# A change to a kernel

A Trainium2 kernel in raw Bass for eight cores. Each change is traced through the code before it is run; then its result is given, and at the end why.

## The inputs

From the reference program:

~~~python
kernel_name = 'mk_prb_d1_jaxref_2048_5a4065'
def setup_inputs(seed: int = 0):
    np.random.seed(seed)
    _w = jnp.asarray
    def _L0_attn_setup():
        import jax, jax.numpy as jnp
        import numpy as np
        NUM_HEADS = 16
        LN_EPS = 1e-05
        def _rope(x):
            S, D = (x.shape[-2], x.shape[-1])
            rot = D // 2
            inv_freq = 1.0 / 10000.0 ** (jnp.arange(0, rot, 2, dtype=jnp.float32) / rot)
            ang = jnp.arange(S, dtype=jnp.float32)[:, None] * inv_freq[None, :]
            ang = jnp.repeat(ang, 2, axis=-1)
            cos, sin = (jnp.cos(ang), jnp.sin(ang))
            xr, xp = (x[..., :rot], x[..., rot:])
            x1, x2 = (xr[..., 0::2], xr[..., 1::2])
            rot_half = jnp.stack((-x2, x1), axis=-1).reshape(xr.shape)
            xr = xr * cos + rot_half * sin
            return jnp.concatenate([xr, xp], axis=-1)
        key = jax.random.key(seed)
        k1, k2, k3 = jax.random.split(key, 3)
        B, S, D = (4, 2048, 2048)
        X = jax.random.normal(k1, (B, S, D), dtype=jnp.float32)
        ln_w = jnp.ones((D,), dtype=jnp.float32)
        ln_b = jnp.zeros((D,), dtype=jnp.float32)
        W_in = jax.random.normal(k2, (D, 3 * D), dtype=jnp.float32) * 0.02
        W_out = jax.random.normal(k3, (D, D), dtype=jnp.float32) * 0.02
        return {'X': X, 'ln_w': ln_w, 'ln_b': ln_b, 'W_in': W_in, 'W_out': W_out}
    _L0_attn_in = _L0_attn_setup()
    def _L0_ffn_setup():
        import jax, jax.numpy as jnp
        import numpy as np
        ZERO_POINT = 128.0
        def _dequant(wq, scale):
            return (wq.astype(jnp.float32) - ZERO_POINT) * scale[:, None]
        key = jax.random.key(seed)
        ks = jax.random.split(key, 7)
        H, I = (2048, 8192)
        B, S = (2, 2048)
        hidden_state = jax.random.normal(ks[0], (B, S, H), dtype=jnp.float32)
        gate_w = jax.random.randint(ks[1], (I, H), 0, 256, dtype=jnp.int32)
        up_w = jax.random.randint(ks[2], (I, H), 0, 256, dtype=jnp.int32)
        down_w = jax.random.randint(ks[3], (H, I), 0, 256, dtype=jnp.int32)
        gate_scale = jax.random.uniform(ks[4], (I,), dtype=jnp.float32) * 0.02
        up_scale = jax.random.uniform(ks[5], (I,), dtype=jnp.float32) * 0.02
        down_scale = jax.random.uniform(ks[6], (H,), dtype=jnp.float32) * 0.02
        return {'hidden_state': hidden_state, 'gate_w': gate_w, 'gate_scale': gate_scale, 'up_w': up_w, 'up_scale': up_scale, 'down_w': down_w, 'down_scale': down_scale}
    _L0_ffn_in = _L0_ffn_setup()
    _d = {
        "L0_attn_X": _L0_attn_in["X"],
        "L0_attn_ln_w": _L0_attn_in["ln_w"],
        "L0_attn_ln_b": _L0_attn_in["ln_b"],
        "L0_attn_W_in": _L0_attn_in["W_in"],
        "L0_attn_W_out": _L0_attn_in["W_out"],
        "L0_ffn_gate_w": _L0_ffn_in["gate_w"],
        "L0_ffn_gate_scale": _L0_ffn_in["gate_scale"],
        "L0_ffn_up_w": _L0_ffn_in["up_w"],
        "L0_ffn_up_scale": _L0_ffn_in["up_scale"],
        "L0_ffn_down_w": _L0_ffn_in["down_w"],
        "L0_ffn_down_scale": _L0_ffn_in["down_scale"],
    }
    _x0 = _d["L0_attn_X"]
    _d["L0_attn_X"] = jax.random.normal(jax.random.fold_in(jax.random.key(seed), 1), (4, 2048, 2048), dtype=_x0.dtype)
    del _x0
    return _d
~~~

## The kernel

This version passes the check below. Parts that the changes do not touch are left out, as marked.

~~~python
import math
from contextlib import ExitStack
import numpy as np
import ml_dtypes
import concourse.bass as bass
import concourse.mybir as mybir
from concourse.bass_utils import run_bass_kernel_spmd
F32 = mybir.dt.float32
BF16 = mybir.dt.bfloat16
AF = mybir.ActivationFunctionType
ALU = mybir.AluOpType
AX = mybir.AxisListType
BF = ml_dtypes.bfloat16
B, S, D, NH, DH, II = 4, 2048, 2048, 16, 128, 8192
ND = D // 128
NT = S // 128
NTO = 8
NI = II // 128
NJ = 64
SCALE = 1.0 / math.sqrt(DH)
EPS = 1e-5
# ... lines 22 to 31 left out
PLACE = [{t: i for i, t in enumerate(ts)} for ts in TILES]
TURNS = [[t for t in ts if t[0][1:] == "R"] for ts in TILES]
DEN_STEP = [5] * 7 + [7]
def plan_of(p):
    work = []
    for i, (kind, t) in enumerate(TILES[p]):
        work += [(0.5 if kind == "V" else 1.0, ("mm", i, c)) for c in range(ND)]
        if kind[1:] == "P":
            work.append((0.0, ("turn", i // 2)))
    total, done, steps = sum(w for w, _ in work), 0.0, [[] for _ in range(64)]
    for w, item in work:
        step = min(63, int(64 * done / total))
        steps[step].append(item)
# ... lines 45 to 49 left out
FILL = [[] for _ in range(64)]
_ORDER = ([(_k, _h) for _k in (0, 1) for _h in range(12)] + [(_k, _h) for _k in (0, 1) for _h in (12, 13)]
          + [(_k, _h) for _k in range(2, 8) for _h in range(14)])
for _i, _item in enumerate(_ORDER):
    FILL[2 + _i * 61 // len(_ORDER)].append(_item)
LATE = [8, 9, 10, 11, 0, 12, 1, 2, 13, 3, 4, 14, 5, 6, 15, 7] + list(range(16, 32))
WHOLE = [sum(_t >= 8 for _t in LATE[:_i + 1]) for _i in range(32)]
BEGUN = [_i + 1 - WHOLE[_i] for _i in range(32)]
PRODUCTS = [(1, 4), (3, 0), (0, 3), (4, 2), (2, 1), (5, 5), (6, 6)]
CASTS = [[[] for _ in range(64)] for _ in range(7)]
for _g in range(7):
    for _q in range(8):
        CASTS[_g][1 + 2 * _q].append(("w", 24 * (_g + 1) + 16 + _q))
        if _g < 6:
            CASTS[_g][17 + 2 * _q].append(("w", 24 * (_g + 2) + _q))
            CASTS[_g][41 + 2 * _q].append(("w", 24 * (_g + 2) + 8 + _q))
    for _q in range(10 if _g < 6 else 4):
        CASTS[_g][44 + 2 * _q].append(("o", 10 * _g + _q))
PARTS = [("w", _n) for _n in range(40)] + [_part for _steps in CASTS for _step in _steps for _part in _step]
RING = {_part: _i for _i, _part in enumerate(PARTS)}
# ... lines 70 to 72 left out
COMING = list(range(13)) + [15, 13, 14]
ORD = [COMING.index(_t) for _t in range(16)]
BY_SCALAR, BY_POOL = [(3, 4), (5, 5), (7, 7), (7, 8)], [(0, 1), (3, 3), (4, 5), (8, 8)]
LAST = [3, 3, 3, 2]
BY_VECTOR = [(1, 3, 5, 7), (0, 1, 3, 5, 7, 9, 11, 13), (1, 4, 7, 10, 13), (1, 4, 7, 10, 13)]
# ... lines 78 to 83 stand in the diff
        d = {}
        def din(name, shape, dtype):
            d[name] = nc.dram_tensor(name, shape, dtype, kind="ExternalInput").ap()
        din("xb", [S, D], F32)
        din("wip", [24, 128, 4096], F32)
# ... lines 89 to 95 stand in the diff
        din("lnbc", [128, ND], F32)
        din("gscp", [128, NI], F32)
        din("uscp", [128, NI], F32)
        din("dsp", [4, 128, 512], F32)
        din("idf", [128, 128], F32)
        d["out"] = nc.dram_tensor("out", [NTO * 128, D], F32, kind="ExternalOutput").ap()
        d["xns"] = nc.dram_tensor("xns", [1024, D], BF16, kind="Internal").ap()
        d["accs"] = nc.dram_tensor("accs", [NTO * 128, D], F32, kind="Internal").ap()
        d["wobs"] = nc.dram_tensor("wobs", [4, 128, 8192], BF16, kind="Internal").ap()
        d["hs"] = nc.dram_tensor("hs", [14, 128, 2048], BF16, kind="Internal").ap()
        d["ctxs"] = nc.dram_tensor("ctxs", [NH, 128, 1024], BF16, kind="Internal").ap()
        self.d = d
        def at(name, shape, dtype, offset):
            return nc.alloc_sbuf_tensor_at(name, shape, dtype, offset=offset)
# ... lines 110 to 114 left out
        self.nmr = at("nmr_sb", [128, NT], F32, c + 2880)
        self.r1p = at("r1p", [128, NT], F32, c + 2944)
# ... lines 117 to 157 left out
        self.xt = [at(f"xt{t}", [128, D], F32, o) for t, o in enumerate(xt_at)]
        self.y = [at(f"y{i}", [128, D], BF16, o) for i, o in enumerate((124672, 202496, 218880, 222976))]
        self.ctxf = at("ctxf", [128, NH * 1024], BF16, a)
        self.early = [at(f"early{i}", [128, 512], F32, a + 32768 + 2048 * i) for i in range(8)]
# ... lines 162 to 168 stand in the diff
        self.su = at("su", [128, 2048], F32, 149248)
# ... lines 170 to 184 stand in the diff
        self.pst = b[2:6]
        self.psc = b[2:4]
        self.pcx = b[4:6]
        self.pm2 = b[6]
        self.pmi = b[7]
        self.po = b[0:4]
        sem = lambda name: st.enter_context(nc.semaphore(name))
# ... lines 192 to 198 left out
        self.s_vself = sem("s_vself")
# ... lines 200 to 241 left out
        self.s_r1p = sem("s_r1p")
# ... lines 243 to 247 left out
        self.s_pr = sem("s_pr")
        self.s_m = sem("s_m")
        self.s_sn = sem("s_sn")
        self.s_c = sem("s_c")
        self.s_f = sem("s_f")
# ... lines 253 to 268 stand in the diff
        return 28 * p + PLACE[p][tile] + 1
    def sync(self, e):
        d = self.d
        self.load_x(e, 0)
        for i, (name, dst) in enumerate([("lnwc", self.lnw), ("lnbc", self.lnb), ("idf", self.idf)]):
            e.dma_start(out=dst[:, :], in_=d[name][:, :]).then_inc(self.s_const[i], 16)
# ... lines 275 to 319 left out
        for i, (name, dst) in enumerate([("gscp", self.gsc), ("uscp", self.usc)]):
            e.dma_start(out=dst[:, :], in_=d[name][:, :]).then_inc(self.s_const[3 + i], 16)
# ... lines 322 to 359 left out
        self.load_job(e, 0)
        e.wait_ge(self.s_bc, 5)
        self.load_job(e, 1)
        e.wait_ge(self.s_po, 16)
        self.load_wob(e, 3)
        for j in range(2, NJ):
# ... lines 366 to 392 stand in the diff
        for q in range(8):
            self.load_wpart(e, 8 * j + q)
    def load_wpart(self, e, n):
        self.load_part(e, ("w", n))
    def load_part(self, e, part):
        i, (kind, n) = RING[part], part
        if i >= 4:
            before = PARTS[i - 4]
            if before[0] == "w":
                e.wait_ge(self.s_wc, before[1] + 1)
            else:
                self.store_part(e, before)
        src = (self.d["wip"][n // 8, :, n % 8 * 512:(n % 8 + 1) * 512] if kind == "w"
               else self.d["wop"][n // 16, :, n % 16 * 512:(n % 16 + 1) * 512])
        e.dma_start(out=self.wf32[i % 4][:, :], in_=src).then_inc(self.s_wl[i % 4], 16)
# ... lines 408 to 412 left out
    def load_turns(self, e, t):
        for name, dst in (("cosp", self.cos), ("sinp", self.sin)):
            e.dma_start(out=dst[:, t * 512:(t + 1) * 512], in_=self.d[name][:, t * 512:(t + 1) * 512]
# ... lines 416 to 432 left out
    def load_rows(self, e, dst, f, t):
        e.dma_start_transpose(out=dst[:, :, :],
                              in_=self.d["xns"][t * 512:(t + 1) * 512, f * 1024:(f + 1) * 1024]
                              ).then_inc(self.s_xl, 16)
    def load_wob(self, e, fg):
        for q in range(2):
            e.wait_ge(self.s_ws[q], 16 * 8 * (fg + 1))
        e.dma_start(out=self.wob[fg][:, :], in_=self.d["wobs"][fg, :, :]).then_inc(self.s_wob[fg], 16)
# ... lines 441 to 456 stand in the diff
        self.out_tensor(e)
        self.gate_tensor(e)
        self.down_tensor(e)
    def first_tensor(self, e):
        e.wait_ge(self.s_const[2], 16)
        e.wait_ge(self.s_bs, 2)
        for _ in range(40):
# ... lines 464 to 643 left out
    def out_tensor(self, e):
# ... lines 645 to 656 left out
        for i in range(4, 32):
# ... lines 658 to 663 left out
            first = 14 if LATE[i] < 8 else 0
            for h in range(first, NH):
                self.outproj(e, i, h, first)
    def outproj(self, e, i, h, first):
        fg, tb = LATE[i] // NTO, LATE[i] % NTO
        m = e.matmul(self.po[i % 4][:, :], self.ctxf[:, h * 1024 + tb * 128:h * 1024 + (tb + 1) * 128],
                     self.wob[fg][:, h * 512:(h + 1) * 512], start=(h == first), stop=(h == NH - 1))
        if h == NH - 1:
            m.then_inc(self.s_po, 1)
    def gate_tensor(self, e):
        e.wait_ge(self.s_bc, 5)
        for j in range(NJ):
            e.wait_ge(self.s_pr, j + 1)
            for i, (w, b) in enumerate(PRODUCTS):
                n = 7 * j + i
                if n >= 8:
                    self.taken_tensor(e, n - 8)
                elif n < 4:
                    e.wait_ge(self.s_poe, WHOLE[28 + n])
                for c in range(8):
                    m = e.matmul(self.bank[n % 8][:, :], self.wc[j % 2][:, w * 1024 + c * 128:w * 1024 + (c + 1) * 128],
                                 self.bc[b][:, c, :], start=(c == 0), stop=(c == 7))
                m.then_inc(self.s_m, 1)
    def taken_tensor(self, e, n):
        j, i = n // 7, n % 7
        if i in (0, 2, 5, 6):
            e.wait_ge(self.s_sn, 4 * j + {0: 1, 2: 2, 5: 3, 6: 4}[i])
# ... lines 691 to 722 stand in the diff
    def vector(self, e):
        for dst, val in ((self.halves, 0.0), (self.ones_f, 1.0), (self.eps_c, EPS),
                         (self.eps2_c, EPS * EPS)):
            e.memset(dst[:, :], val).then_inc(self.s_vconst, 1)
# ... lines 727 to 735 left out
    def first_vector(self, e):
# ... lines 737 to 746 left out
        e.tensor_scalar(self.xt[7][:, :], self.xt[7][:, :], self.ngm[:, 7:8], self.sc[:, 7:8], ALU.add, ALU.mult
# ... lines 748 to 782 left out
    def stats_vector(self, e, t):
# ... lines 784 to 793 left out
        e.tensor_scalar(self.ngm[:, t:t + 1], self.mv[:, t, 0:1], -1.0, None, ALU.mult).then_inc(self.s_ng, 1)
    def odd_vector(self, e, k, cs):
        for c in cs:
            n = 16 * k + c
            e.wait_ge(self.s_tr, n + 1)
            e.tensor_scalar(self.xn2[k][:, c * 512:(c + 1) * 512], self.pst[n % 4][:, :], self.lnw[:, c:c + 1],
                            self.lnb[:, c:c + 1], ALU.mult, ALU.add).then_inc(self.s_td, 1)
    def turn_vector(self, e, p, r):
# ... lines 802 to 812 left out
        dst, size = (self.q2[p % 2], 1024) if kind[0] == "Q" else (self.k2[p % 2], 2048)
# ... lines 814 to 826 left out
    def bound_vector(self, e, p):
# ... lines 828 to 830 left out
        e.wait_ge(self.s_vself, self.nv)
        self.vmark(e.tensor_add(self.qm[:, :], self.qm[:, :], self.km[:, :]))
        e.wait_ge(self.s_vself, self.nv)
# ... lines 834 to 862 left out
    def sum_vector(self, e, u, part):
# ... lines 864 to 874 left out
        if part == 2:
            e.wait_ge(self.s_sm, 3 * u + 3)
            self.vmark(e.tensor_add(t[:, 0:1024], t[:, 0:1024], t[:, 1024:2048]))
            e.wait_ge(self.s_vself, self.nv)
# ... lines 879 to 881 left out
    def scale_vector(self, e, u):
# ... lines 883 to 889 left out
        if g < 7:
            if g >= 2:
                e.wait_ge(self.s_cd[h % 2], 16 * (g - 1))
            dst, o = self.ctx[g % 2], h % 2 * 1024 + qg * 512
        else:
            dst, o = self.ctxf, h * 1024 + qg * 512
        e.tensor_mul(dst[:, o:o + 512], self.pcx[u % 2][:, :], self.rb[:, :]).then_inc(self.s_cx, 1)
    def out_vector(self, e):
# ... lines 898 to 907 left out
        e.tensor_scalar(self.r1p[:, 0:NTO], self.rstd[:, 0:NTO], 1.0, None, ALU.add)
        e.tensor_mul(self.nmr[:, 0:NTO], self.ngm[:, 0:NTO], self.rstd[:, 0:NTO]).then_inc(self.s_r1p, 1)
        e.wait_ge(self.s_po, 24)
        self.prep_first(e, 0)
        self.prep_second(e, 0)
    def rows_of_products(self, e, lo, hi):
        e.wait_ge(self.s_xl, 64)
        x1t, x2u, x1u, x2t = self.bc[0], self.bc[1], self.x1u, self.x2t
        for dst, one, two, op in ((2, x1t, x2u, ALU.add), (3, x1u, x2u, ALU.subtract), (4, x2t, x1t, ALU.subtract),
                                  (5, x1t, x1u, ALU.add), (6, x2t, x2u, ALU.add))[lo:hi]:
            e.tensor_tensor(self.bc[dst][:, :, :], one[:, :, :], two[:, :, :], op).then_inc(self.s_bc, 1)
# ... lines 919 to 934 stand in the diff
        e.tensor_add(wc[:, 2048:4096], wr[:, 0:2048], wc[:, 0:2048])
    def prep_second(self, e, j):
        wr, wc = self.wr[j % 2], self.wc[j % 2]
        e.tensor_add(wc[:, 4096:5120], wc[:, 0:1024], wc[:, 1024:2048])
        e.tensor_tensor(wc[:, 5120:6144], wr[:, 1024:2048], wc[:, 0:1024], ALU.subtract)
        e.tensor_tensor(wc[:, 6144:7168], wr[:, 0:1024], wc[:, 1024:2048], ALU.subtract).then_inc(self.s_pr, 1)
    def gate_vector(self, e):
        for j in range(NJ):
            p = j // 2
# ... lines 944 to 950 stand in the diff
                e.wait_ge(self.s_h, 2 * p if j % 2 else 2 * p - 2)
            e.tensor_add(c2t, b[:, :], self.sd[:, :]).then_inc(self.s_c, 1)
            if j + 1 < NJ:
                self.prep_second(e, j + 1)
            e.wait_ge(self.s_sn, 4 * j + 2)
            e.wait_ge(self.s_m, 7 * j + 4)
            e.tensor_add(c2u, a[:, :], self.scg[:, :]).then_inc(self.s_c, 1)
            e.tensor_add(c1t, a[:, :], self.sd[:, :]).then_inc(self.s_c, 1)
            e.wait_ge(self.s_c, 6 * j + 2)
            e.tensor_tensor(c2u, c2u, b[:, :], ALU.subtract).then_inc(self.s_c, 1)
            e.wait_ge(self.s_m, 7 * j + 5)
# ... lines 962 to 995 stand in the diff
    def scalar(self, e):
        self.first_scalar(e)
        self.attn_scalar(e)
# ... lines 999 to 1056 left out
    def scale_scalar(self, e, t):
        e.wait_ge(self.s_mv, ORD[t] + 1)
        self.amark(e.activation(self.lnv[:, t:t + 1], self.mv[:, t:t + 1, 1], AF.Ln, bias=self.eps2_c[:, :],
                                scale=1.0 + EPS))
        e.wait_ge(self.s_aself, self.na)
        e.activation(self.sc[:, t:t + 1], self.lnv[:, t:t + 1], AF.Exp, scale=-0.5).then_inc(self.s_sc, 1)
    def row_scalar(self, e, t, size):
        e.wait_ge(self.s_sc, ORD[t] + 1)
        e.wait_ge(self.s_ng, ORD[t] + 1)
        self.amark(e.activation(self.nm[:, t:t + 1], self.sc[:, t:t + 1], AF.Identity, scale=self.ngm[:, t:t + 1]))
        e.wait_ge(self.s_aself, self.na)
        e.activation(self.xt[t][:, 0:size], self.xt[t][:, 0:size], AF.Identity, bias=self.nm[:, t:t + 1],
                     scale=self.sc[:, t:t + 1]).then_inc(self.s_xha, 1)
    def dev_scalar(self, e, k):
# ... lines 1071 to 1074 left out
        e.activation(self.rstd[:, lo:hi], self.ln2[:, lo:hi], AF.Exp, scale=-0.5).then_inc(self.s_rs, 1)
    def chunks_scalar(self, e, k, cs):
        for c in cs:
            n = 16 * k + c
            e.wait_ge(self.s_tr, n + 1)
            e.activation(self.xn2[k][:, c * 512:(c + 1) * 512], self.pst[n % 4][:, :], AF.Identity,
                         bias=self.lnb[:, c:c + 1], scale=self.lnw[:, c:c + 1]).then_inc(self.s_te, 1)
    def made_scalar(self, e, kind, t):
        self.evict_scalar(e, 0, PLACE[0][kind, t])
    def evict_scalar(self, e, p, i):
        kind, t = TILES[p][i]
        n = 28 * p + i
        src = self.pj[n % 2]
        e.wait_ge(self.s_pj, n + 1)
        if kind == "V":
            if p >= 2:
                e.wait_ge(self.s_av, 64 * (p - 1))
            e.activation(self.v2[p % 2][:, t * 256:(t + 1) * 256], src[:, 0:256], AF.Copy).then_inc(self.s_ev, 1)
        elif kind[1] == "R":
# ... lines 1094 to 1099 left out
            e.activation(self.rraw[r % 2][:, :], src[:, :], AF.Copy).then_inc(self.s_ev, 1)
        else:
            dst, size = (self.q2[p % 2], 1024) if kind[0] == "Q" else (self.k2[p % 2], 2048)
# ... lines 1103 to 1105 left out
            e.activation(dst[0:64, size + t * 512:size + t * 512 + 512], src[64:128, :], AF.Copy).then_inc(self.s_ev, 1)
    def attn_scalar(self, e):
        for n in range(64 * 8):
# ... lines 1109 to 1117 left out
            e.activation(self.ebig[:, kb * 512:kb * 512 + 512], self.psc[n % 2][:, :], AF.Exp,
                         bias=self.biasc[g % 2][:, hh:hh + 1], scale=SCALE).then_inc(self.s_ex, 1)
# ... lines 1120 to 1123 left out
            else:
                for k, h in FILL[s]:
                    if h == 13:
                        e.wait_ge(self.s_pf, k + 1)
                        e.activation(self.early[k][:, :], self.po[k % 2][:, :], AF.Copy).then_inc(self.s_pp, 1)
    def out_scalar(self, e):
        for i in range(32):
            t, fg = LATE[i] % NTO, LATE[i] // NTO
            dst = self.d["accs"][t * 128:(t + 1) * 128, fg * 512:(fg + 1) * 512]
            if fg == 0:
                e.wait_ge(self.s_poa, BEGUN[i])
                e.dma_start(out=dst, in_=self.early[t][:, :]).then_inc(self.s_ae, 16)
            else:
# ... lines 1137 to 1140 left out
                e.activation(self.xst[n % 8][:, :], self.po[i % 4][:, :], AF.Copy).then_inc(self.s_poe, 1)
                e.wait_ge(self.s_poe, n + 1)
                e.dma_start(out=dst, in_=self.xst[n % 8][:, :]).then_inc(self.s_as[n % 8], 16)
    def gate_scalar(self, e):
# ... lines 1145 to 1149 left out
        for j in range(NJ):
            d, c, f, g = (self.bank[(7 * j + i) % 8] for i in (0, 2, 5, 6))
            if j:
                self.finish_scalar(e, j - 1, 3)
            e.wait_ge(self.s_m, 7 * j + 1)
            if j:
                e.wait_ge(self.s_c, 6 * (j - 1) + 3)
            e.activation(self.sd[:, :], d[:, :], AF.Copy).then_inc(self.s_sn, 1)
            if j:
                self.finish_scalar(e, j - 1, 0)
            e.wait_ge(self.s_m, 7 * j + 3)
            if j:
                e.wait_ge(self.s_ad, 2 * j)
            e.activation(self.scg[:, :], c[:, :], AF.Copy).then_inc(self.s_sn, 1)
            self.finish_scalar(e, j, 2)
            self.finish_scalar(e, j, 1)
            e.wait_ge(self.s_m, 7 * j + 6)
            if j:
                e.wait_ge(self.s_ad, 2 * j - 1)
            e.activation(self.sf[:, :], f[:, :], AF.Copy).then_inc(self.s_sn, 1)
            e.wait_ge(self.s_m, 7 * j + 7)
            e.activation(self.scg[:, :], g[:, :], AF.Copy).then_inc(self.s_sn, 1)
        self.finish_scalar(e, NJ - 1, 3)
        self.finish_scalar(e, NJ - 1, 0)
    def finish_scalar(self, e, j, t):
        p, up = j // 2, j % 2
        dst = (self.su if up else self.sg[p % 2])[:, t * 512:(t + 1) * 512]
        if t in (1, 2):
            e.wait_ge(self.s_c, 6 * j + (5 if t == 1 else 1))
        else:
            e.wait_ge(self.s_ad, 2 * j + (2 if t == 0 else 1))
        scale = (self.usc if up else self.gsc)[:, 2 * p + t // 2:2 * p + t // 2 + 1]
# ... lines 1182 to 1213 stand in the diff
            self.cast_part(e, ("w", q))
        self.row_pool(e, 4, 0)
        self.y_pool(e, 0)
        self.y_pool(e, 1)
# ... lines 1218 to 1255 left out
        for j in range(NJ):
            p = j // 2
            dst = self.su if j % 2 else self.sg[p % 2]
            c1t, c2u = dst[:, 0:512], dst[:, 1536:2048]
# ... lines 1260 to 1265 left out
            if j % 2 == 0:
                continue
            h = self.hres[p] if p < 16 else self.hring[p % 2]
            if p >= 18:
                e.wait_ge(self.s_hd[p % 2], 16 * ((p - 16) // 2))
            for half in (1, 0):
                e.wait_ge(self.s_f, 4 * j + (3 if half else 4))
# ... lines 1273 to 1278 stand in the diff
    def cast_part(self, e, part):
        i, (kind, n) = RING[part], part
        e.wait_ge(self.s_wl[i % 4], 16 * (i // 4 + 1))
        if kind == "o":
# ... lines 1283 to 1290 left out
    def row_pool(self, e, t, first):
        e.wait_ge(self.s_sc, ORD[t] + 1)
        e.wait_ge(self.s_ng, ORD[t] + 1)
        e.tensor_scalar(self.xt[t][:, first:], self.xt[t][:, first:], self.ngm[:, t:t + 1], self.sc[:, t:t + 1],
                        ALU.add, ALU.mult).then_inc(self.s_xhp, 1)
    def y_pool(self, e, n):
# ... lines 1297 to 1307 left out
        e.tensor_scalar(self.y[YBUF[n]][:, :], self.xt[t][:, :], self.rstd[:, t:t + 1], self.sqa[:, t:t + 1],
                        ALU.mult, ALU.mult).then_inc(self.s_y, 1)
# ... lines 1310 to 1330 left out
def host_prep(inputs):
    X = np.asarray(inputs["L0_attn_X"], dtype=np.float32)
    ln_w = np.asarray(inputs["L0_attn_ln_w"], dtype=np.float32)
    ln_b = np.asarray(inputs["L0_attn_ln_b"], dtype=np.float32)
    W_in = np.ascontiguousarray(np.asarray(inputs["L0_attn_W_in"], dtype=np.float32))
    W_out = np.asarray(inputs["L0_attn_W_out"], dtype=np.float32)
    gw = np.asarray(inputs["L0_ffn_gate_w"])
    uw = np.asarray(inputs["L0_ffn_up_w"])
    dw = np.asarray(inputs["L0_ffn_down_w"])
    gs = np.asarray(inputs["L0_ffn_gate_scale"], dtype=np.float32)
    us = np.asarray(inputs["L0_ffn_up_scale"], dtype=np.float32)
    ds = np.asarray(inputs["L0_ffn_down_scale"], dtype=np.float32)
    wip = np.empty((24, 128, 4096), np.float32)
    turned = np.concatenate([np.arange(0, 64), np.arange(128, 192), np.arange(64, 128), np.arange(192, 256)])
    for g in range(8):
        for w, base in enumerate((0, 2048, 4096)):
            blk = W_in[:, base + 2 * g * 128: base + 2 * g * 128 + 256]
            if w < 2:
                blk = blk[:, turned]
            wip[g * 3 + w] = blk.reshape(16, 128, 256).transpose(1, 0, 2).reshape(128, 4096)
    wop = np.empty((4, 128, 8192), np.float32)
    for fg in range(4):
        blk = W_out[:, fg * 512:(fg + 1) * 512]
        wop[fg] = blk.reshape(16, 128, 512).transpose(1, 0, 2).reshape(128, 8192)
    def pack_gu(wq):
        a = wq.astype(np.float32).astype(BF)
        a = a.reshape(32, 2, 128, 2, 8, 128).transpose(0, 5, 1, 3, 4, 2)
        a = np.stack([a[:, :, 0, 1], a[:, :, 1, 0], a[:, :, 0, 0], a[:, :, 1, 1]], axis=2)
        return np.ascontiguousarray(a).reshape(32, 128, 4096)
# ... lines 1360 to 1367 stand in the diff
        lnbc=np.ascontiguousarray(ln_b.reshape(ND, 128).T),
        gscp=np.ascontiguousarray(gs.reshape(NI, 128).T),
        uscp=np.ascontiguousarray(us.reshape(NI, 128).T),
        dsp=np.ascontiguousarray(np.broadcast_to(ds.reshape(4, 1, 512), (4, 128, 512))),
        idf=np.eye(128, dtype=np.float32),
    )
    inv_freq = (1.0 / (10000.0 ** (np.arange(0, 64, 2, dtype=np.float32)
                                   / np.float32(64.0)))).astype(np.float32)
    in_maps = []
    for c in range(8):
        b, qh = c // 2, c % 2
        off = qh * 1024
        pos = (np.arange(S) + off) % S
        ang = pos[:, None].astype(np.float32) * inv_freq[None, :]
        ang2 = np.repeat(ang, 2, axis=1)
        m = dict(shared)
        cos, sin = np.cos(ang2).T.astype(np.float32), np.sin(ang2).T.astype(np.float32)
        m["cosp"] = np.ascontiguousarray(np.concatenate([cos, cos], axis=0))
        sin[0::2] *= -1.0
        m["sinp"] = np.ascontiguousarray(np.concatenate([sin, sin], axis=0))
        m["xb"] = np.ascontiguousarray(np.concatenate([X[b, off:], X[b, :off]], axis=0))
        in_maps.append(m)
    return in_maps
def kernel(**inputs):
    in_maps = host_prep(inputs)
    nc = build_program()
    res = run_bass_kernel_spmd(nc, in_maps, core_ids=list(range(8)))
    Y = np.empty((B, S, D), np.float32)
# ... lines 1396 to 1400 left out
~~~

## The check

Each version is built for the chip and then run in the instruction-level simulator with its race detector on. The run must end, and the outputs must be finite and agree with the reference within bounds. A version can fail by a data race, a semaphore race, a deadlock, NaN or inf, wrong values, a read of memory that it has not written, or a refusal by the build. The simulator fills memory that was never written with NaN and refuses most reads of bytes that still belong to an earlier tile.

## Change 1, to the kernel above

~~~diff
--- before.py
+++ after.py
@@ -78,6 +78,33 @@
 BY_REST = [tuple(_c for _c in range(16) if _c not in _cs) for _cs in BY_VECTOR]
 OUT = [(_n % 16 in BY_VECTOR[_n // 16], sum((_i % 16 in BY_VECTOR[_i // 16]) == (_n % 16 in BY_VECTOR[_n // 16])
                                             for _i in range(_n + 1))) for _n in range(64)]
+GROUPS = [[(0, (2, 3), (1024, 1536, "-")), (4, (3,), (0, 1024, "+"))],
+          [(0, (1, 3), (0,)), (4, (0, 1), (0, 512, "-"))],
+          [(4, (2, 0), (1536,)), (0, (0, 3), (0, 1536, "+"))],
+          [(4, (0,), (512, 1536, "+"))]]
+BLOCKS = [(2, 3), (0, 1, 3), (0, 2, 3), (0,)]
+STEPS = 128
+PAIRS = list(range(16)) + [30, 31] + list(range(16, 30))
+RAW = [(_i, _b) for _i in range(STEPS) for _b in BLOCKS[_i // 16 % 4]]
+RAWS = {_x: _n for _n, _x in enumerate(RAW)}
+MADE = []
+for _i in range(STEPS):
+    _g, _row = _i // 16 % 4, []
+    for _j, _x in enumerate(GROUPS[_g]):
+        if len(_x[2]) == 3:
+            _by_vector = _i < 2 or (_g == 0 and _j == 1) or (_g == 3 and _i % 2 == 0)
+            _row.append((_j, "v" if _by_vector else "p"))
+    MADE.append(_row)
+COUNT = {_e: [sum(_x[1] == _e for _row in MADE[:_i + 1] for _x in _row) for _i in range(STEPS)] for _e in "vp"}
+DONE = []
+DONE_STEP = []
+for _f in range(2):
+    DONE += [(_t, 2 * _f + 1, 4 + _t) for _t in range(4)] + [(_t, 2 * _f, _t) for _t in range(4)]
+    for _t in range(4):
+        DONE += [(4 + _t, 2 * _f, 4 + _t), (4 + _t, 2 * _f + 1, 8 + _t)]
+    DONE_STEP += [64 * _f + _k for _k in (36, 39, 42, 45)]
+    DONE_STEP += ([64 + _k for _k in (3, 4, 5, 6, 7, 7, 8, 8, 9, 9, 10, 10)] if _f == 0 else
+                  [64 + _k for _k in (53, 55, 57, 59)] + [128] * 8)
 class Program:
     def __init__(self, nc, st):
         self.nc = nc
@@ -89,7 +116,7 @@
         din("wop", [4, 128, 8192], F32)
         din("gbp", [32, 128, 4096], BF16)
         din("ubp", [32, 128, 4096], BF16)
-        din("dwp", [32, 128, 4096], BF16)
+        din("dwp", [128, 128, 1024], BF16)
         din("cosp", [128, S], F32)
         din("sinp", [128, S], F32)
         din("lnwc", [128, ND], F32)
@@ -162,7 +189,9 @@
         wob_at = [145152, a + 49152, 87808, 145152]
         self.wob = [at(f"wob{i}", [128, 8192], BF16, o) for i, o in enumerate(wob_at)]
         self.xst = [at(f"xst{i}", [128, 512], F32, (161536, 136960)[i // 4] + 2048 * (i % 4)) for i in range(8)]
-        self.hres = [at(f"hres{i}", [128, 2048], BF16, a + 4096 * i) for i in range(16)]
+        self.hall = [at("hall0", [128, 16, 2048], BF16, a), at("hall1", [128, 2, 2048], BF16, 161536),
+                     at("hall2", [128, 14, 2048], BF16, 169728)]
+        self.hres = [self.hall[0][:, i, :] for i in range(16)]
         self.wc = [at(f"wc{i}", [128, 7168], BF16, 87808 + 14336 * i) for i in range(2)]
         self.wr = [at(f"wr{i}", [128, 4096], BF16, 116480 + 8192 * i) for i in range(2)]
         self.sg = [at(f"sg{i}", [128, 2048], F32, 132864 + 8192 * i) for i in range(2)]
@@ -170,15 +199,19 @@
         self.sd = at("sd", [128, 512], F32, 157440)
         self.scg = at("scg", [128, 512], F32, 159488)
         self.sf = at("sf", [128, 512], F32, 227072)
-        self.hring = [at(f"hring{i}", [128, 2048], BF16, 161536 + 4096 * i) for i in range(2)]
+        self.hring = [self.hall[1][:, i, :] for i in range(2)]
         self.bc = [at(f"bc{i}", [128, 8, 512], BF16, 169728 + 8192 * k) for i, k in enumerate((0, 6, 2, 3, 4, 5, 1))]
         self.x1u = at("x1u", [128, 8, 512], BF16, 104192)
         self.x2t = at("x2t", [128, 8, 512], BF16, 128768)
-        self.hback = [at(f"hback{i}", [128, 2048], BF16, 169728 + 4096 * i) for i in range(14)]
-        self.accl = [at(f"accl{i}", [128, 512], F32, 132864 + 2048 * i) for i in range(8)]
-        self.xl = [at(f"xl{i}", [128, 512], F32, o) for i, o in enumerate((157440, 159488, 227072))]
-        self.dtmp = [at(f"dtmp{i}", [128, 512], F32, 149248 + 2048 * i) for i in range(2)]
-        self.dsc = [at(f"dsc{i}", [128, 512], F32, 153344 + 2048 * i) for i in range(2)]
+        self.hback = [self.hall[2][:, i, :] for i in range(14)]
+        self.raw = [at(f"raw{i}", [128, 1024], BF16, 116480 + 2048 * i) for i in range(8)]
+        self.wd = [[at(f"wd{i}{j}", [128, 1024], BF16, 87808 + 4096 * i + 2048 * j) for j in range(2)] for i in range(2)]
+        self.hd = [[at(f"hd{i}{j}", [128, 2, 512], BF16, o) for j, o in enumerate(os)]
+                   for i, os in enumerate(((96000, 98048), (100096, 157440)))]
+        self.xl = [at(f"xl{i}", [128, 512], F32, 102144 + 2048 * i) for i in range(3)]
+        self.accl = [at(f"accl{i}", [128, 512], F32, 108288 + 2048 * i) for i in range(3)]
+        self.dsc = [at(f"dsc{i}", [128, 512], F32, o) for i, o in enumerate((114432, 159488))]
+        self.sums = [at(f"sums{i}", [128, 512], F32, 132864 + 2048 * i) for i in range(12)]
         self.bank = [nc.alloc_psum_tensor(f"bank{i}", [128, 512], F32) for i in range(8)]
         b = self.bank
         self.pj = b[0:2]
@@ -253,16 +286,23 @@
         self.s_ad = sem("s_ad")
         self.s_h = sem("s_h")
         self.s_hd = [sem(f"s_hd{i}") for i in range(2)]
-        self.s_hb = sem("s_hb")
+        self.s_hb = [sem(f"s_hb{i}") for i in range(7)]
         self.s_ds = [sem(f"s_ds{i}") for i in range(2)]
-        self.s_dk = sem("s_dk")
-        self.s_dt = sem("s_dt")
-        self.s_dv = sem("s_dv")
-        self.s_do = sem("s_do")
+        self.s_lr = [sem(f"s_lr{i}") for i in range(8)]
+        self.s_wd = sem("s_wd")
+        self.s_hv = sem("s_hv")
+        self.s_hp = sem("s_hp")
+        self.s_sp = sem("s_sp")
+        self.s_pg = sem("s_pg")
+        self.s_ed = sem("s_ed")
+        self.s_ea = sem("s_ea")
         self.s_lx = [sem(f"s_lx{i}") for i in range(3)]
+        self.s_la = [sem(f"s_la{i}") for i in range(3)]
         self.s_rx = sem("s_rx")
-        self.s_la = [sem(f"s_la{i}") for i in range(8)]
-        self.s_st = [sem(f"s_st{i}") for i in range(8)]
+        self.s_ra = sem("s_ra")
+        self.s_fm = sem("s_fm")
+        self.s_fn = sem("s_fn")
+        self.s_st = [sem(f"s_st{i}") for i in range(12)]
         self.nv = 0
         self.na = 0
     def evicted(self, p, tile):
@@ -366,27 +406,28 @@
             self.load_job(e, j)
             if j >= 37 and j % 2:
                 self.spill_h(e, (j - 5) // 2)
-        for k in range(3):
-            self.load_job(e, NJ + k)
+        for n in range(8):
+            e.wait_ge(self.s_pr, NJ - 1 if n < 4 else NJ)
+            self.load_raw(e, n)
+        for p in range(28, 30):
+            e.wait_ge(self.s_hd[p % 2], 16 * 7)
+        e.wait_ge(self.s_m, 7 * NJ)
+        for i in range(2):
+            self.load_h(e, i)
         e.wait_ge(self.s_h, 64)
         for q in range(2):
             self.load_ds(e, q)
-        for p in range(28, 30):
-            e.wait_ge(self.s_hd[p % 2], 16 * 7)
-        e.wait_ge(self.s_m, 7 * NJ)
-        for i in range(7):
-            self.load_h(e, i)
-        self.load_job(e, NJ + 3)
-        for i in range(7, 14):
-            self.load_h(e, i)
-        for k in range(4, 32):
-            self.load_job(e, NJ + k)
-            if k in (10, 18):
-                q = k // 8 + 1
-                e.wait_ge(self.s_dv, 8 * (q - 1))
-                self.load_ds(e, q)
-        for r in range(8):
-            e.wait_ge(self.s_st[r], 16 * 4)
+        for n in range(8, len(RAW)):
+            if n % 2 == 0 and n // 2 - 3 < 7:
+                for i in (2 * (n // 2 - 3), 2 * (n // 2 - 3) + 1):
+                    self.load_h(e, i)
+            if RAW[n] == (75, 2):
+                e.wait_ge(self.s_fn, 16)
+                for q in (2, 3):
+                    self.load_ds(e, q)
+            self.load_raw(e, n)
+        for i in range(12):
+            e.wait_ge(self.s_st[i], 16 * (4 if 4 <= i < 8 else 2))
     def load_x(self, e, t):
         e.dma_start(out=self.xt[t][:, :], in_=self.d["xb"][t * 128:(t + 1) * 128, :]).then_inc(self.s_ldx[t], 16)
     def load_w(self, e, j):
@@ -441,16 +482,22 @@
     def load_job(self, e, j):
         if j >= 2:
             e.wait_ge(self.s_pr, j - 1)
-        src = self.d["dwp"][j - NJ, :, :] if j >= NJ else self.d["ubp" if j % 2 else "gbp"][j // 2, :, :]
+        src = self.d["ubp" if j % 2 else "gbp"][j // 2, :, :]
         e.dma_start(out=self.wr[j % 2][:, :], in_=src).then_inc(self.s_lw[j % 2], 16)
     def spill_h(self, e, p):
         if p < 30:
             e.wait_ge(self.s_h, 2 * p + 2)
             e.dma_start(out=self.d["hs"][p - 16, :, :], in_=self.hring[p % 2][:, :]).then_inc(self.s_hd[p % 2], 16)
     def load_h(self, e, i):
-        e.dma_start(out=self.hback[i][:, :], in_=self.d["hs"][i, :, :]).then_inc(self.s_hb, 16)
+        e.dma_start(out=self.hback[i][:, :], in_=self.d["hs"][i, :, :]).then_inc(self.s_hb[i // 2], 16)
     def load_ds(self, e, q):
         e.dma_start(out=self.dsc[q % 2][:, :], in_=self.d["dsp"][q, :, :]).then_inc(self.s_ds[q % 2], 16)
+    def load_raw(self, e, n):
+        i, b = RAW[n]
+        if n >= 8:
+            e.wait_ge(self.s_wd, RAW[n - 8][0] + 1)
+        e.dma_start(out=self.raw[n % 8][:, :], in_=self.d["dwp"][64 * (i // 64) + 16 * b + i % 16, :, :]
+                    ).then_inc(self.s_lr[n % 8], 16)
     def tensor(self, e):
         self.first_tensor(e)
         self.attn_tensor(e)
@@ -691,32 +738,73 @@
         else:
             e.wait_ge(self.s_c, 6 * j + {1: 4, 3: 3, 4: 6}[i])
     def down_tensor(self, e):
-        for k in range(32):
-            q, kk = k // 8, k % 8
-            e.wait_ge(self.s_pr, NJ + k + 1)
-            if k == 0:
-                e.wait_ge(self.s_h, 32)
-            if k == 4:
-                e.wait_ge(self.s_hb, 16 * 14)
-            if k == 7:
+        for i in range(STEPS):
+            f, g, k = i // 64, i // 16 % 4, i % 16
+            e.wait_ge(self.s_wd, i + 1)
+            e.wait_ge(self.s_hv, COUNT["v"][i])
+            if COUNT["p"][i]:
+                e.wait_ge(self.s_hp, COUNT["p"][i])
+            if i == 16:
                 e.wait_ge(self.s_h, 64)
-            for tb in range(8):
-                if kk == 0 and q:
-                    e.wait_ge(self.s_dv, 8 * (q - 1) + tb + 1)
-                elif kk == 0:
-                    self.taken_tensor(e, 7 * NJ - 8 + tb)
-                for i in range(8):
-                    m = e.matmul(self.bank[tb][:, :], self.inner(8 * kk + i, tb),
-                                 self.wc[k % 2][:, i * 512:(i + 1) * 512], start=(kk == 0 and i == 0),
-                                 stop=(kk == 7 and i == 7))
-                if kk == 7:
-                    m.then_inc(self.s_dt, 1)
-                elif tb == 7:
-                    m.then_inc(self.s_dk, 1)
-    def inner(self, block, tb):
-        p, o = block // 2, block % 2 * 1024 + tb * 128
-        rows = self.hres[p] if p < 16 else self.hback[p - 16] if p < 30 else self.hring[p % 2]
-        return rows[:, o:o + 128]
+                for q in range(7):
+                    e.wait_ge(self.s_hb[q], 32)
+            for j, (first, _, rows) in enumerate(GROUPS[g]):
+                for t in range(4):
+                    if k == 0:
+                        self.free_tensor(e, f, g, j, t)
+                    for o in range(2):
+                        src = (self.hd[i % 2][j][:, o, t * 128:(t + 1) * 128] if len(rows) == 3
+                               else self.rows_of(k, rows[0] + t * 128, 128)[:, o, :])
+                        m = e.matmul(self.bank[first + t][:, :], src, self.wd[i % 2][j][:, o * 512:(o + 1) * 512],
+                                     start=(k == 0 and o == 0), stop=(k == 15 and o == 1))
+                    if k == 15:
+                        m.then_inc(self.s_pg, 1)
+            if k < 15:
+                m.then_inc(self.s_sp, 1)
+    def rows_of(self, k, o, size):
+        if k < 8:
+            return self.hall[0][:, 2 * k:2 * k + 2, o:o + size]
+        if k == 8:
+            return self.hall[1][:, :, o:o + size]
+        return self.hall[2][:, 2 * (k - 9):2 * (k - 9) + 2, o:o + size]
+    def free_tensor(self, e, f, g, j, t):
+        if g == 0 and f == 0:
+            self.taken_tensor(e, 7 * NJ - 8 + (t if j == 0 else 4 + t))
+        elif g == 0:
+            e.wait_ge(self.s_ed, 18 + 2 * t if j == 0 else 26 + 2 * t)
+        elif g == 1 and j == 0:
+            e.wait_ge(self.s_ed, 32 * f + t + 1)
+        elif g == 1:
+            e.wait_ge(self.s_ea, 12 * f + t + 1)
+        elif g == 2 and j == 0:
+            e.wait_ge(self.s_ea, 12 * f + 5 + t)
+        elif g == 2:
+            e.wait_ge(self.s_ed, 32 * f + 9 + t)
+        else:
+            e.wait_ge(self.s_ea, 12 * f + 9 + t)
+    def left(self, e, i):
+        if i % 16 == 15:
+            e.wait_ge(self.s_pg, self.products(i // 16 + 1))
+        else:
+            e.wait_ge(self.s_sp, i + 1 - i // 16)
+    def products(self, n):
+        return 28 * (n // 4) + 8 * (n % 4)
+    def sum_rows(self, e, i, engine):
+        k = i % 16
+        for j, by in MADE[i]:
+            if by != engine:
+                continue
+            if i < 2:
+                e.wait_ge(self.s_m, 7 * (NJ - 1))
+            else:
+                self.left(e, i - 2)
+            if i < 16 and k == 8:
+                e.wait_ge(self.s_h, 64)
+            if i < 16 and k > 8:
+                e.wait_ge(self.s_hb[k - 9], 32)
+            one, two, op = GROUPS[i // 16 % 4][j][2]
+            e.tensor_tensor(self.hd[i % 2][j][:, :, :], self.rows_of(k, one, 512), self.rows_of(k, two, 512),
+                            ALU.add if op == "+" else ALU.subtract).then_inc(self.s_hv if engine == "v" else self.s_hp, 1)
     def vmark(self, inst):
         inst.then_inc(self.s_vself, 1)
         self.nv += 1
@@ -919,16 +1007,8 @@
     def prep_first(self, e, j):
         wr, wc = self.wr[j % 2], self.wc[j % 2]
         e.wait_ge(self.s_lw[j % 2], 16 * (j // 2 + 1))
-        if 2 <= j <= NJ + 1:
+        if j >= 2:
             e.wait_ge(self.s_m, 7 * (j - 1))
-        elif j > NJ and (j - NJ) % 8 == 1:
-            e.wait_ge(self.s_dt, j - NJ - 1)
-        elif j > NJ:
-            k = j - NJ - 2
-            e.wait_ge(self.s_dk, k - k // 8 + 1)
-        if j >= NJ:
-            e.tensor_scalar(wc[:, 0:4096], wr[:, :], -128.0, None, ALU.add).then_inc(self.s_pr, 1)
-            return
         self.vmark(e.tensor_scalar(wc[:, 0:2048], wr[:, 2048:4096], -128.0, None, ALU.add))
         self.vmark(e.tensor_scalar(wr[:, 0:2048], wr[:, 0:2048], -128.0, None, ALU.add))
         e.wait_ge(self.s_vself, self.nv)
@@ -944,7 +1024,10 @@
             b, a, x = (self.bank[(7 * j + i) % 8] for i in (1, 3, 4))
             dst = self.su if j % 2 else self.sg[p % 2]
             c1t, c1u, c2t, c2u = (dst[:, 512 * i:512 * i + 512] for i in range(4))
-            self.prep_first(e, j + 1)
+            if j + 1 < NJ:
+                self.prep_first(e, j + 1)
+            else:
+                self.weights_vector(e, 0)
             e.wait_ge(self.s_sn, 4 * j + 1)
             e.wait_ge(self.s_m, 7 * j + 2)
             if p >= 2 - j % 2:
@@ -962,34 +1045,101 @@
             e.tensor_add(c1u, x[:, :], self.scg[:, :]).then_inc(self.s_c, 1)
             e.wait_ge(self.s_c, 6 * j + 3)
             e.tensor_tensor(c1t, c1t, x[:, :], ALU.subtract).then_inc(self.s_c, 1)
+    def weights_vector(self, e, i):
+        if i < 2:
+            e.wait_ge(self.s_m, 7 * (NJ - 1))
+        else:
+            self.left(e, i - 2)
+        group = GROUPS[i // 16 % 4]
+        for j, (_, parts, _) in enumerate(group):
+            for b in parts:
+                n = RAWS[i, b]
+                e.wait_ge(self.s_lr[n % 8], 16 * (n // 8 + 1))
+            raw, dst = [self.raw[RAWS[i, b] % 8] for b in parts], self.wd[i % 2][j]
+            if len(parts) == 1:
+                m = e.tensor_scalar(dst[:, :], raw[0][:, :], -128.0, None, ALU.add)
+            else:
+                m = e.tensor_tensor(dst[:, :], raw[0][:, :], raw[1][:, :], ALU.subtract)
+        m.then_inc(self.s_wd, 1)
+        self.sum_rows(e, i, "v")
     def down_vector(self, e):
-        e.wait_ge(self.s_r1p, 1)
-        for k in range(32):
-            if k < 31:
-                self.prep_first(e, NJ + k + 1)
-            if 1 <= k % 8 <= 4:
-                for tb in (2 * (k % 8) - 2, 2 * (k % 8) - 1):
-                    self.rest_vector(e, 8 * (k // 8) + tb)
-            if k % 8 < 7:
-                continue
-            q = k // 8
-            e.wait_ge(self.s_ds[q % 2], 16 * (q // 2 + 1))
-            for tb in range(8):
-                n = 8 * q + tb
-                e.wait_ge(self.s_dt, n + 1)
-                if n >= 2:
-                    e.wait_ge(self.s_do, n - 1)
-                e.tensor_mul(self.dtmp[n % 2][:, :], self.bank[tb][:, :], self.dsc[q % 2][:, :]).then_inc(self.s_dv, 1)
-                e.wait_ge(self.s_dv, n + 1)
-                e.wait_ge(self.s_rx, n + 1)
-                e.tensor_add(self.accl[tb][:, :], self.accl[tb][:, :], self.dtmp[n % 2][:, :]).then_inc(self.s_do, 1)
-    def rest_vector(self, e, n):
-        tb, x = n % 8, self.xl[n % 3]
-        e.wait_ge(self.s_lx[n % 3], 16 * (n // 3 + 1))
-        self.vmark(e.tensor_scalar(x[:, :], x[:, :], self.r1p[:, tb:tb + 1], self.nmr[:, tb:tb + 1], ALU.mult, ALU.add))
-        e.wait_ge(self.s_la[tb], 16 * (n // 8 + 1))
-        e.wait_ge(self.s_vself, self.nv)
-        e.tensor_add(self.accl[tb][:, :], self.accl[tb][:, :], x[:, :]).then_inc(self.s_rx, 1)
+        e.wait_ge(self.s_h, 64)
+        n = 0
+        for i in range(1, STEPS + 1):
+            g = i // 16 - 1
+            if i % 16 == 1 and i > 16:
+                self.add_first(e, g)
+            if i < STEPS:
+                self.weights_vector(e, i)
+            if i % 16 == 1 and i > 16:
+                self.add_rest(e, g)
+            while n < 32 and DONE_STEP[n] == i < STEPS:
+                self.finish_vector(e, n)
+                n += 1
+        self.add_first(e, 7)
+        while n < 32:
+            if n == 28:
+                self.add_rest(e, 7)
+            self.finish_vector(e, n)
+            n += 1
+    def adds(self, e, dst, one, two, op=ALU.add):
+        e.tensor_tensor(dst[:, :], one[:, :], two[:, :], op).then_inc(self.s_ed, 1)
+    def add_first(self, e, n):
+        f, g = n // 4, n % 4
+        at, b, base = self.sums, self.bank, self.products(n)
+        if g == 0:
+            for t in range(4):
+                if f:
+                    e.wait_ge(self.s_st[t], 16)
+                e.wait_ge(self.s_ea, 12 * f + t + 1)
+                e.wait_ge(self.s_pg, base + t + 1)
+                self.adds(e, at[t], at[4 + t], b[t])
+        elif g == 1:
+            for t in range(4):
+                e.wait_ge(self.s_ea, 12 * f + t + 1)
+                e.wait_ge(self.s_pg, base + t + 1)
+                self.adds(e, at[4 + t], at[4 + t], b[t])
+            for t in range(4):
+                e.wait_ge(self.s_ea, 12 * f + 5 + t)
+                self.adds(e, at[8 + t], at[8 + t], b[t])
+        elif g == 2:
+            for t in range(4):
+                e.wait_ge(self.s_ed, 32 * f + t + 1)
+                e.wait_ge(self.s_ea, 12 * f + 9 + t)
+                self.adds(e, at[t], at[t], at[4 + t])
+        else:
+            for t in range(2):
+                self.add_last(e, f, t, base)
+    def add_rest(self, e, n):
+        f, g = n // 4, n % 4
+        at, b, base = self.sums, self.bank, self.products(n)
+        if g == 2:
+            for t in range(4):
+                e.wait_ge(self.s_pg, base + 4 + t + 1)
+                e.wait_ge(self.s_ed, 32 * f + 13 + t)
+                self.adds(e, at[t], at[t], b[t])
+                e.wait_ge(self.s_ed, 32 * f + 9 + t)
+                self.adds(e, at[8 + t], at[8 + t], b[t], ALU.subtract)
+        elif g == 3:
+            for t in range(2, 4):
+                self.add_last(e, f, t, base)
+    def add_last(self, e, f, t, base):
+        at, b = self.sums, self.bank
+        e.wait_ge(self.s_pg, base + t + 1)
+        e.wait_ge(self.s_ea, 12 * f + 9 + t)
+        self.adds(e, at[4 + t], at[4 + t], b[4 + t])
+        e.wait_ge(self.s_ed, 32 * f + 18 + 2 * t)
+        self.adds(e, at[8 + t], at[8 + t], b[4 + t])
+    def finish_vector(self, e, n):
+        _, q, slot = DONE[n]
+        f, o, t = n // 16, n % 16, slot % 4
+        dst = self.sums[slot]
+        e.wait_ge(self.s_ds[q % 2], 16 * (f + 1))
+        e.wait_ge(self.s_ed, 32 * f + (5 + t if o < 4 else 17 + 2 * t if o < 8 else 25 + 2 * t if slot < 8 else 26 + 2 * t))
+        e.tensor_mul(dst[:, :], dst[:, :], self.dsc[q % 2][:, :]).then_inc(self.s_fm, 1)
+        e.wait_ge(self.s_ra, n + 1)
+        e.wait_ge(self.s_fm, n + 1)
+        e.tensor_add(dst[:, :], dst[:, :], self.xl[n % 3][:, :]).then_inc(self.s_fn, 1)
     def amark(self, inst):
         inst.then_inc(self.s_aself, 1)
         self.na += 1
@@ -1182,32 +1332,46 @@
         e.activation(dst, dst, AF.Identity if up else AF.Silu, scale=scale).then_inc(self.s_f, 1)
     def down_scalar(self, e):
         e.wait_ge(self.s_h, 64)
-        for tb in range(8):
-            self.load_acc(e, tb)
-        for q in range(4):
-            for n in range(8 * q, 8 * q + 8):
-                self.load_rest(e, n)
-            for n in range(8 * q, 8 * q + 8):
-                self.store_out(e, n)
-            if q < 3:
-                for n in range(8 * q, 8 * q + 8):
-                    e.wait_ge(self.s_st[n % 8], 16 * (q + 1))
-                    self.load_acc(e, n + 8)
+        e.wait_ge(self.s_m, 7 * NJ)
+        e.wait_ge(self.s_r1p, 1)
+        for n in range(3):
+            self.load_rest(e, n)
+        for n in range(2):
+            self.rest_scalar(e, n)
+        for n in range(32):
+            f, o = n // 16, n % 16
+            if o == 0:
+                self.copy_scalar(e, f, 0)
+                self.copy_scalar(e, f, 1)
+            if o == 4:
+                self.copy_scalar(e, f, 2)
+            self.store_out(e, n)
+            if n + 3 < 32:
+                self.load_rest(e, n + 3)
+            if n + 2 < 32:
+                self.rest_scalar(e, n + 2)
+    def copy_scalar(self, e, f, g):
+        for t in range(4):
+            slot, before = (4 + t, 2 * f) if g == 0 else (8 + t, f) if g == 1 else (4 + t, 2 * f + 1)
+            if before:
+                e.wait_ge(self.s_st[slot], 16 * before)
+            e.wait_ge(self.s_pg, self.products(4 * f + g) + (0 if g == 2 else 4) + t + 1)
+            e.activation(self.sums[slot][:, :], self.bank[4 + t][:, :], AF.Copy).then_inc(self.s_ea, 1)
+    def rest_scalar(self, e, n):
+        tb = DONE[n][0]
+        e.wait_ge(self.s_lx[n % 3], 16 * (n // 3 + 1))
+        e.activation(self.xl[n % 3][:, :], self.xl[n % 3][:, :], AF.Identity, bias=self.nmr[:, tb:tb + 1],
+                     scale=self.r1p[:, tb:tb + 1]).then_inc(self.s_rx, 1)
     def load_rest(self, e, n):
-        t, fg = n % 8, n // 8
-        if n >= 3:
-            e.wait_ge(self.s_rx, n - 2)
-        e.dma_start(out=self.xl[n % 3][:, :], in_=self.d["xb"][t * 128:(t + 1) * 128, fg * 512:(fg + 1) * 512]
-                    ).then_inc(self.s_lx[n % 3], 16)
-    def load_acc(self, e, n):
-        t, fg = n % 8, n // 8
-        e.dma_start(out=self.accl[t][:, :], in_=self.d["accs"][t * 128:(t + 1) * 128, fg * 512:(fg + 1) * 512]
-                    ).then_inc(self.s_la[t], 16)
+        tb, q, _ = DONE[n]
+        for name, dst, sem in (("xb", self.xl, self.s_lx), ("accs", self.accl, self.s_la)):
+            e.dma_start(out=dst[n % 3][:, :], in_=self.d[name][tb * 128:(tb + 1) * 128, q * 512:(q + 1) * 512]
+                        ).then_inc(sem[n % 3], 16)
     def store_out(self, e, n):
-        t, fg = n % 8, n // 8
-        e.wait_ge(self.s_do, n + 1)
-        e.dma_start(out=self.d["out"][t * 128:(t + 1) * 128, fg * 512:(fg + 1) * 512], in_=self.accl[t][:, :]
-                    ).then_inc(self.s_st[t], 16)
+        tb, q, slot = DONE[n]
+        e.wait_ge(self.s_fn, n + 1)
+        e.dma_start(out=self.d["out"][tb * 128:(tb + 1) * 128, q * 512:(q + 1) * 512], in_=self.sums[slot][:, :]
+                    ).then_inc(self.s_st[slot], 16)
     def gpsimd(self, e):
         self.row_pool(e, 3, 1024)
         for q in range(4):
@@ -1273,6 +1437,15 @@
                 o = half * 1024
                 e.tensor_mul(h[:, o:o + 1024], self.sg[p % 2][:, o:o + 1024], self.su[:, o:o + 1024]
                              ).then_inc(self.s_h, 1)
+        n = 0
+        for i in range(STEPS + 1):
+            if i < STEPS:
+                self.sum_rows(e, i, "p")
+            while n < 32 and (DONE_STEP[n] <= i + 3 and n < 26 or i == STEPS):
+                e.wait_ge(self.s_rx, n + 1)
+                e.wait_ge(self.s_la[n % 3], 16 * (n // 3 + 1))
+                e.tensor_add(self.xl[n % 3][:, :], self.xl[n % 3][:, :], self.accl[n % 3][:, :]).then_inc(self.s_ra, 1)
+                n += 1
     def cast_pool(self, e, j):
         for q in range(8):
             self.cast_part(e, ("w", 8 * j + q))
@@ -1360,8 +1533,8 @@
     gbp = pack_gu(gw)
     ubp = pack_gu(uw)
     a = dw.astype(np.float32).astype(BF)
-    a = a.reshape(4, 512, 8, 8, 128)
-    dwp = np.ascontiguousarray(a.transpose(0, 2, 4, 3, 1)).reshape(32, 128, 4096)
+    a = a.reshape(2, 2, 512, 32, 2, 128)[:, :, :, PAIRS].reshape(2, 2, 512, 16, 2, 2, 128)
+    dwp = np.ascontiguousarray(a.transpose(0, 5, 1, 3, 6, 4, 2)).reshape(128, 128, 1024)
     shared = dict(
         wip=wip, wop=wop, gbp=gbp, ubp=ubp, dwp=dwp,
         lnwc=np.ascontiguousarray(ln_w.reshape(ND, 128).T),
~~~

### Trace

1. Hunks in order.
- Tables: GROUPS, BLOCKS, STEPS=128, PAIRS, RAW, MADE, COUNT, DONE, DONE_STEP.
- `dwp` becomes [128,128,1024]. hall0/1/2 become parents of hres, hring and hback. New raw, wd, hd and sums; xl, accl and dsc move; dtmp goes.
- Semaphores: s_hb becomes 7, s_st 12, s_la 3. New: s_lr, s_wd, s_hv, s_hp, s_sp, s_pg, s_ed, s_ea, s_ra, s_fm, s_fn.
- The sync tail loads raw, h and ds. Tensor runs 7 block products per f. Vector makes weights and sums, scalar copies banks and prepares the residual, and pool makes row sums and adds accl. The host repacks dwp.

2. Is the algebra right? Host axes after the reshape are (f, a, col, k, o, half, row). The transpose gives index 64f+32half+16a+k, so b=2·half+a, as `16 * b` reads it. Rows: A11=0, A21=512, A12=1024, A22=1536. Products:
- Pa=(A12-A22)(B21-B22), Pb=(A11+A12)B22
- Pc=A11(B12-B22), Pd=(A11-A21)(B11-B12)
- Pe=A22(B21-B11), Pf=(A11+A22)(B11-B22)
- Pg=(A21+A22)B11

Pb+Pc=C12 and Pe+Pg=C21. Pa+Pb+Pe+Pf expands to A11B11+A12B21=C11. Pc+Pd-Pf+Pg leaves A21B12+A22B22=C22. The -128 cancels in differences and is applied in single-block weights. Byte differences up to 255 are exact in BF16.

3. Does inner order match? PAIRS puts 30,31 at k=8, which `rows_of` takes from hall1 (hring[30%2]=0). k=9 takes hall2 items 0,1, which are pairs 16,17. Agreed.

4. Do the vector sums form those expressions? f=0:
- s_ed 1-4: at[t]=Pb+Pa. 5-8: at[4+t]=Pb+Pc. 9-12: at[8+t]=Pd+Pc.
- 13-16: at[t]+=Pe. 17+2t: +Pf. 18+2t: at[8+t]-=Pf.
- 25+2t: at[4+t]=Pe+Pg. 26+2t: at[8+t]+=Pg.

The total is 32, and `finish_vector` waits 5+t, 17+2t, 25+2t or 26+2t accordingly. DONE's (tb,q,slot) rows match C12, C11, C21, C22.

5. Layout in bytes. wd is 87808..96000 and hd is 96000, 98048, 100096 (to 102144), all inside wc[0], plus 157440 (sd). xl is 102144..108288, accl ..114432, dsc0 ..116480: wc[1]. raw is 116480..132864: both wr. sums is 132864..157440: sg0, sg1, su. hall2 ends at 227072. The extents do not grow.

6. Is the old data dead? wd[0]/hd[0] are written after `e.wait_ge(self.s_m, 7 * (NJ - 1))`=441, so job 62, wc[0]'s last reader, is done. hd[1][1] over sd is written at i=1, after `down_vector` waits s_h 64. xl and accl follow s_m 448 on scalar. dsc0 follows s_m 448 and dsc1 (old scg) s_h 64 on sync. raw 0-3 wait s_pr 63 (prep_second(62) finished wr[0]) and raw 4-7 wait 64. hback overwrites bc after s_m 448, and the spills are covered by s_hd 112 each. The first copies into sums follow s_h 64.

7. Raw ring: load n waits `s_wd` for the step of n-8, and the reader waits 16·(n//8+1) on its own slot semaphore. At most 3 raws are used per step. Step 0 uses n=0,1; step 16 uses blocks 0,1,3. Every part in GROUPS is in BLOCKS.

8. Double buffers: step i waits `left(i-2)`. For i=18, s_sp≥17-1=16: steps 0..14 give 15 and step 16 the 16th. For i=17, left(15) waits s_pg 8. products(3)=24, products(4)=28, and g3 adds only 4. Pool and vector alternate on hd[..][0] in group 3 behind the same wait. Tensor waits cumulative s_hv and s_hp; i=2 expects hv=5, hp=1, which the MADE rule gives.

9. h readiness: summing at k=8 waits s_h 64, and k>8 waits s_hb[k-9] 32, the sum of exactly two DMAs. Tensor reads rows directly only from i=16, after s_h 64 and all seven s_hb. Step 0's vector read of hres 0,1 follows job 62's printed s_h wait of 60.

10. PSUM reuse. Could tensor overwrite a bank being read? g1 banks 0-3 wait ed t+1. g1 banks 4-7 wait ea t+1. g2 banks 4-7 wait ea 5+t. g2 banks 0-3 wait ed 9+t (both reads, 5+t and 9+t). g3 waits ea 9+t. f=1 g0 waits ed 18+2t and 26+2t. Each is the bank's last reader. First use waits taken_tensor(440+t) and (444+t); 440%8=0, so the banks agree. Every vector add has at most one PSUM input.

11. sums reuse: copies wait s_st 16·2f, 16·f or 16·(2f+1). add_first(4) waits s_st[t] 16 before rewriting slots 0-3. In-place chains wait on s_ed or s_fm.

12. Residual ring: load_rest(n+3) follows store_out(n), which waits s_fn n+1. Finish n waited s_ra n+1, so pool's read of accl is done too. `rest_scalar` multiplies by r1p and adds nmr, after s_r1p 1, as before. The waits ordering the accs stores stand in gate_scalar lines that are left out; the loads stay on the same engine.

13. Deadlock? Pool takes item n at i=DONE_STEP[n]-3. It needs s_rx n+1, hence finish n-2 at step D', whose weights need tensor step D'-2. The condition is D'≤D-1. n=6: 67≤68. n=9: D=71, D'=70. n=11: 72, 71. n=15: 74, 73. n=22: 121, 117. n=25: 128, 123, with pool at i=125. All hold. Items 26-31 come after the last sum.

14. Group borders: at i=65 vector runs add_first(3), weights 65 (needs left(63)), then add_rest(3), which frees banks for tensor step 64. Weights 65 does not need step 64. Scalar's copy(0,2) follows store 3 at step 45, before group 2 ends at 47. Copy(1,0) follows finish 15 at step 74, before 79.

15. Does sync's `s_fn` 16 at RAW (75,2) block? Finish 15 is at vector step 74, whose raws (74,2),(74,3) precede it in the list. dsc's f=0 readers are then done, and f=1 waits s_ds 32. It closes.

16. Semaphore total: 21 are dropped and 40 added. The full count lies in lines left out, so it stays a small risk. BF16 rounding of row sums adds some error, similar in kind to the gate's own summed products.

17. Nothing printed breaks. The riskiest new access is the pool/vector/tensor exchange on hd and wd, closed by `self.left(e, i - 2)`; the tightest liveness margin is equality, as at n=9. The forecast is a pass, with residual doubt on tolerance, semaphore count and hidden lines.

Verdict before the run: it passes the check (chance of passing: 86 in 100).

### Result

The version passed the check. It also gave the right result on a Trainium2 chip.

## Why change 1 passed

A near version failed with a data race:

~~~text
PsumBankConflict: PSUM bank conflict (core 0): DVE READ(bank4) and the earlier Activation READ(bank4) both use PSUM bank 4, partitions 0-31, and nothing orders them: the earlier instruction is Activation instruction #1585 and engine DVE is only synchronized with Activation instructions through #1576.
Prior Instruction I-23682 : ACT Activation out=[dt.float32@sums4_196_set:[[512, 128], [1, 512]]] in=[dt.float32@bank4_set:[[512, 128], [1, 512]], 0, 1, 0] func=ActivationFunctionType.Copy  update:S[s_ea]++1
[cut]
~~~

From that version to this one:

~~~diff
--- before.py
+++ after.py
@@ -782,5 +782,4 @@
             e.wait_ge(self.s_ed, 32 * f + 9 + t)
         else:
-            e.wait_ge(self.s_ed, 32 * f + 13 + t)
             e.wait_ge(self.s_ea, 12 * f + 9 + t)
     def left(self, e, i):
@@ -1107,6 +1106,6 @@
             for t in range(4):
                 e.wait_ge(self.s_ed, 32 * f + t + 1)
-                e.wait_ge(self.s_pg, base + t + 1)
-                self.adds(e, at[t], at[t], b[4 + t])
+                e.wait_ge(self.s_ea, 12 * f + 9 + t)
+                self.adds(e, at[t], at[t], at[4 + t])
         else:
             for t in range(2):
@@ -1443,5 +1442,5 @@
             if i < STEPS:
                 self.sum_rows(e, i, "p")
-            while n < 32 and DONE_STEP[n] <= min(i + 3, STEPS):
+            while n < 32 and (DONE_STEP[n] <= i + 3 and n < 26 or i == STEPS):
                 e.wait_ge(self.s_rx, n + 1)
                 e.wait_ge(self.s_la[n % 3], 16 * (n // 3 + 1))
~~~

The change could most easily have broken in group 2, where `copy_scalar(e, f, 2)` reads banks 4 to 7 into `sums[4 + t]`, and the same product Pe must also be added into `at[t]`. Here VectorE waits `e.wait_ge(self.s_ea, 12 * f + 9 + t)` and runs `self.adds(e, at[t], at[t], at[4 + t])`. It takes Pe from SBUF after the copy has finished and never touches the bank.

The near version waited only on `s_ed` and `s_pg`, then read `b[4 + t]`. The scalar copy waits on the same `s_pg` value, so both engines could read one bank together. The message names this: DVE READ(bank4) against Activation READ(bank4), whose output is `sums4` and whose update is `s_ea`. DVE was synchronized only through #1576, short of #1585. The deciding rule is in the message, and the Trainium skill's PSUM page agrees: two engines may not access one bank and quadrant at once, read against read included.

With ScalarE the only reader of those banks, TensorE may refill them for group 3 after `12 * f + 9 + t` on `s_ea` alone. The removed `s_ed` wait of `32 * f + 13 + t` had guarded the VectorE read that no longer exists.

The trace in hindsight. The forecast was right. Step 10 came nearest to the point: it matched each bank's refill wait to the last reader, including `s_ea` 9+t for group 3, but it did not ask whether two engines read one bank without an order between them. Step 11 covered the reuse of `sums`. The trace did not single out that group 2 adds Pe from SBUF rather than from the bank, though its list of readers is consistent with that.

The recounts hold: 21 semaphores dropped and 40 added, products(3)=24, products(4)=28, and n=9 at equality (70 against 70). Steps 12 and 16 leaned on left-out lines, for the accs stores and the semaphore total. The passing check settles the doubts on tolerance and semaphore count; the chip run also gave the right result.

To carry over. When a product in PSUM feeds two sums through two engines, check that their reads of the bank are ordered, since a shared wait on the matmul does not order them. If one engine takes the copy in SBUF instead, check its wait on that copy and that the bank's refill waits for the remaining reader.
